# A change to a kernel

A Trainium2 kernel in raw Bass. Each change is traced through the code before it is run; then its result is given, and at the end why.

## The inputs

The reference program's inputs, by name, type and shape:

~~~text
x: float32 [6250, 256]
src: int32 [100000]
dst: int32 [100000]
L0_gnn_W: float32 [4, 64, 256]
L0_gnn_att: float32 [4, 128]
L0_mix_Wqkv: float32 [256, 768]
L0_mix_Wout: float32 [256, 256]
L0_mix_gamma: float32 [256]
L0_ffn_W_gat: float32 [256, 16]
L0_ffn_att_src: float32 [4, 4]
L0_ffn_att_dst: float32 [4, 4]
L0_ffn_b_gat: float32 [16]
L0_ffn_ln_gamma: float32 [16]
L0_ffn_ln_beta: float32 [16]
L0_ffn_W1: float32 [4, 256, 512]
L0_ffn_b1: float32 [4, 512]
L0_ffn_W2: float32 [4, 512, 256]
L0_ffn_b2: float32 [4, 256]
L0_ffn_edge_index: int32 [2, 131072]
~~~

## The kernel

This version passes the check below. Parts that the changes do not touch are left out, as marked.

~~~python
from contextlib import ExitStack
import concourse.bass as bass
from concourse import mybir
P = 128
N = 6250
NT = (N + P - 1) // P
NPAD = NT * P
LAST = N - (NT - 1) * P
D = 256
H = 4
EPS = 1e-5
NEG = -1.0e30
NOWHERE = 1 << 20
HIS = 64
MIX_HEADS, MIX_DIM = 8, 32
# ... lines 16 to 20 left out
I32 = mybir.dt.int32
ALU = mybir.AluOpType
ACT = mybir.ActivationFunctionType
AX = mybir.AxisListType.X
class Graph:
    def __init__(self, name, edges, width, chunk, cols, slope):
        self.name, self.edges, self.width, self.chunk, self.cols, self.slope = name, edges, width, chunk, cols, slope
        self.per_head = cols // H
        self.chunks = width // chunk
        self.row = cols + H
        self.state = cols + 2 * H
        assert width % chunk == 0 and self.chunks % 2 == 0 and P * width >= edges
GNN = Graph("gnn", 100000, 784, 14, 256, 0.01)
FFN = Graph("ffn", 131072, 1024, 16, 16, 0.2)
SORT_BLOCKS = P
SORT_TILES = FFN.width // P
PUT_TILES = 2
def first(i):
    return isinstance(i, int) and i == 0
def in_pairs(eng, count, step):
    for s in range(2):
        step(s, 0, s)
    with eng.Fori(1, count // 2) as i:
        for s in range(2):
            step(i * 2 + s, i, s)
    if count % 2:
        step(count - 1, count // 2, 0)
def tile_rows(t):
    return LAST if isinstance(t, int) and t == NT - 1 else P
def heads(ap, per_head):
    return ap.unsqueeze(2).to_broadcast([P, H, per_head])
class Kernel:
    def __init__(self, nc, io):
        self.nc, self.io = nc, io
        self.keep = ExitStack()
        self.scratch, self.sems = {}, {}
        self.part = "all"
    def sb(self, stack, name, shape, dt=F32):
        return stack.enter_context(self.nc.sbuf_tensor(f"{self.part}_{name}", list(shape), dt))
    def several(self, stack, name, *shapes):
        sizes = [1] * len(shapes)
        for n, shape in enumerate(shapes):
            for d in shape[1:]:
                sizes[n] *= d
        whole, at, views = self.sb(stack, name, [P, sum(sizes)]), 0, []
        for shape, size in zip(shapes, sizes):
            view = whole[0:shape[0], at:at + size]
            if len(shape) == 3:
                view = view.rearrange("p (a b) -> p a b", b=shape[2])
            elif len(shape) == 4:
                view = view.rearrange("p (a b c) -> p a b c", b=shape[2], c=shape[3])
            views.append(view)
            at += size
        return views
    def ps(self, stack, name, shape, dt=F32):
        return stack.enter_context(self.nc.psum_tensor(f"{self.part}_{name}", list(shape), dt))
    def sem(self, stack, name):
        sem = self.nc.alloc_semaphore(f"{self.part}_{name}")
# ... lines 79 to 89 left out
        return t
    def setup(self):
        nc, io, keep = self.nc, self.io, self.keep
        self.ident = self.sb(keep, "ident", [P, P])
        self.ones = self.sb(keep, "ones", [P, P])
# ... lines 95 to 102 stand in the diff
        self.row_dram = {"gnn": self.dram("gnn_rows", [NPAD, GNN.row]), "ffn": self.dram("ffn_rows", [NPAD, FFN.row])}
        self.qkv_dram = self.dram("qkv", [NPAD, 3 * D])
        self.seg_dram = {g.name: self.dram(f"seg_{g.name}", [P * g.width, 1 + H]) for g in (GNN, FFN)}
        self.state_dram = {g.name: self.dram(f"state_{g.name}", [P * g.width, g.state]) for g in (GNN, FFN)}
        self.carry_dram = {g.name: self.dram(f"carry_{g.name}", [P, g.state]) for g in (GNN, FFN)}
        self.lo_dram = self.dram("dst_lo", [P, FFN.width], I32)
        self.sorted_dram = self.dram("sorted_src", [P * FFN.width, 1], I32)
        self.kmax = self.sb(keep, "kmax", [P, D])
        ident, ones, below = self.ident, self.ones, self.below
        with ExitStack() as here:
            block = here.enter_context(nc.Block())
            @block.gpsimd
            def _(pool):
                pool.memset(ident[:, :], 0.0)
                pool.memset(ones[:, :], 1.0)
                pool.drain()
                pool.affine_select(out=ident[:, :], in_=ident[:, :], compare_op=ALU.not_equal, fill=1.0,
                                   base=0, pattern=[[-1, P]], channel_multiplier=1)
                pool.affine_select(out=below[:, :], in_=ones[:, :], compare_op=ALU.is_gt, fill=0.0,
                                   base=0, pattern=[[1, P]], channel_multiplier=-1)
            @block.vector
# ... lines 124 to 131 stand in the diff
        X = self.X
        with ExitStack() as here:
            cleared, loaded = self.sem(here, "cleared"), self.sem(here, "loaded")
            block = here.enter_context(nc.Block())
            @block.vector
            def _(dve):
                dve.memset(X[:, NT - 1, :], 0.0).then_inc(cleared, 1)
            @block.sync
            def _(sp):
                sp.dma_start(X[:, 0:NT - 1, :], x[0:(NT - 1) * P, :].rearrange("(t p) d -> p t d", p=P)).then_inc(loaded, 16)
                sp.wait_ge(cleared, 1)
                sp.dma_start(X[0:LAST, NT - 1, :], x[(NT - 1) * P:N, :]).then_inc(loaded, 16)
                sp.wait_ge(loaded, 32)
    def segments(self, g, dst):
        nc = self.nc
        W = g.width
        U = 16
        groups = W // U
        with ExitStack() as here:
# ... lines 151 to 171 left out
            padded, loaded, iota_made = self.sem(here, "padded"), self.sem(here, "dst_loaded"), self.sem(here, "iota_made")
# ... lines 173 to 203 left out
                def step(n, i, s):
                    pe.wait_ge(hot, n + 1)
                    for u in range(U):
                        mm = pe.matmul(hist[:, :], oh_lo[:, s, u, :], oh_hi[:, s, u, :],
                                       start=(first(n) and u == 0), stop=False, skip_group_check=True)
                    mm.then_inc(counted, 1)
# ... lines 210 to 227 left out
                def step(n, i, s):
                    if not first(i):
                        dve.wait_ge(counted, n - 1)
                    for out, part, size in ((oh_lo, lo, P), (oh_hi, hi, HIS)):
                        ins = dve.tensor_tensor(out[:, s, :, :], iota[:, 0:size].unsqueeze(1).to_broadcast([P, U, size]),
                                                part[:, bass.ds(n * U, U)].unsqueeze(2).to_broadcast([P, U, size]),
                                                ALU.is_equal)
                    ins.then_inc(hot, 1)
# ... lines 236 to 322 left out
    def project(self):
        nc, io = self.nc, self.io
        ident, ones = self.ident, self.ones
        kmax = self.kmax
        with ExitStack() as here:
# ... lines 328 to 376 left out
            def _(pe):
# ... lines 378 to 387 left out
                def step(t, i, s):
# ... lines 389 to 391 left out
                    for k in range(2):
                        mm = pe.transpose(tp[:, s, k * P:(k + 1) * P], xn[:, s, k * P:(k + 1) * P], ident[:, :])
# ... lines 394 to 402 left out
                    for k in range(2):
                        mm = pe.matmul(pv[:, s, 0:D], xt[:, s, k, :], wqkv[:, k, 2 * D:3 * D], start=(k == 0), stop=(k == 1))
# ... lines 405 to 407 left out
                for k in range(2):
                    mm = pe.transpose(tp[:, k, 0:P], km[:, k * P:(k + 1) * P], ident[:, :])
# ... lines 410 to 412 left out
                for k in range(2):
                    mm = pe.matmul(pz[:, 0, k * P:(k + 1) * P], ones[:, :], kdiag[:, k, :], start=True, stop=True)
                mm.then_inc(k_spread, 1)
            @block.scalar
            def _(act):
# ... lines 418 to 422 left out
                def step(t, i, s):
                    act.wait_ge(turned, t + 1)
                    if not first(i):
                        act.wait_ge(projected, t - 1)
                    act.activation(xt[:, s, :, :].rearrange("p k n -> p (k n)"), tp[:, s, 0:D], ACT.Copy).then_inc(xt_ready, 1)
                    act.wait_ge(projected, t + 1)
                    if not first(i):
                        act.wait_ge(z_out[s], i * 16)
                        act.wait_ge(qkv_out[s], i * 16)
                    act.activation(z_row[:, s, :], pz[:, s, 0:D + 2 * H], ACT.Copy)
                    act.activation(self.ed["gnn"][:, bass.ds(t, 1), :].rearrange("p a h -> p (a h)"),
                                   pz[:, s, D + H:D + 2 * H], ACT.Copy)
                    act.activation(qkv[:, s, 2 * D:3 * D], pv[:, s, 0:D], ACT.Copy).then_inc(z_evac, 1)
                in_pairs(act, NT, step)
            @block.vector
            def _(dve):
                dve.memset(att[:, :, :], 0.0).then_inc(att_clear, 1)
                dve.memset(km[:, :], NEG)
                def step(t, i, s):
                    if not first(i):
                        dve.wait_ge(turned, t - 1)
                    dve.tensor_scalar(xn[:, s, :], self.X[:, bass.ds(t, 1), :].rearrange("p a d -> p (a d)"),
                                      mean[:, bass.ds(t, 1)], rstd[:, bass.ds(t, 1)], ALU.subtract, ALU.mult) \
                       .then_inc(xn_ready, 1)
                    dve.drain()
                    dve.wait_ge(projected, t + 1)
                    if not first(i):
                        dve.wait_ge(qkv_out[s], i * 16)
                    rows = tile_rows(t)
                    dve.tensor_tensor(km[0:rows, :], km[0:rows, :], pqk[0:rows, s, D:2 * D], ALU.max)
                    dve.tensor_copy(qkv[:, s, 0:2 * D], pqk[:, s, :]).then_inc(qk_evac, 1)
# ... lines 454 to 456 left out
                dve.wait_ge(k_turned, 1)
                dve.tensor_reduce(kcol[:, :], tp[:, :, 0:P], AX, ALU.max)
                dve.drain()
                for k in range(2):
                    ins = dve.tensor_scalar(kdiag[:, k, :], ident[:, :], kcol[:, k:k + 1], None, ALU.mult)
# ... lines 462 to 476 stand in the diff
                [P, 2, P],
# ... lines 478 to 493 stand in the diff
            names = ("w_loaded", "shifted", "k_exp", "summed", "ctx_ready", "cw_made", "cw_ready", "q_shifted", "q_exp",
                     "q_ready", "q_turned", "qt_ready", "mixed", "mix_evac", "var_ready", "std_ready")
            (w_loaded, shifted, k_exp, summed, ctx_ready, cw_made, cw_ready, q_shifted, q_exp,
             q_ready, q_turned, qt_ready, mixed, mix_evac, var_ready, std_ready) = (self.sem(here, n) for n in names)
# ... lines 498 to 565 stand in the diff
            def _(dve):
                dve.memset(eps[:, :], EPS)
                dve.memset(bmask[:, :], 0.0)
                dve.drain()
# ... lines 570 to 582 stand in the diff
                ins.then_inc(ctx_ready, 1)
                dve.drain()
                dve.wait_ge(cw_made, 1)
# ... lines 586 to 636 stand in the diff
        W, T = FFN.width, SORT_TILES
        ident = self.ident
        dst, src = io["L0_ffn_edge_index"][1, :], io["L0_ffn_edge_index"][0, :]
        flat = "p a b -> p (a b)"
        self.dcol, self.src_lo, self.src_hi = self.several(stack, "columns", [P, T, P], [P, T, P], [P, T, P])
        self.lo, self.hi = self.sb(stack, "lo", [P, T, P], BF16), self.sb(stack, "hi", [P, T, P], BF16)
        dcol, src_lo, src_hi, lo, hi = self.dcol, self.src_lo, self.src_hi, self.lo, self.hi
        with ExitStack() as here:
# ... lines 645 to 656 left out
            def _(pe):
                for n in range(2):
                    pe.wait_ge(raw_ready, n + 1)
                    for j in range(T):
                        mm = pe.transpose(tp[:, j // 4, (j % 4) * P:(j % 4 + 1) * P], rawf[:, j * P:(j + 1) * P], ident[:, :])
                    mm.then_inc(raw_turned, 1)
# ... lines 663 to 690 left out
    def sort_parts(self, stack):
        nc, io = self.nc, self.io
        W, T = FFN.width, SORT_TILES
# ... lines 694 to 697 left out
        (oht, intra, slot, to_p, to_w, free_sb, looked) = self.several(
            stack, "sort_small",
            [P, 2, W],
            [P, 2, T],
            [P, 2, T],
            [P, PUT_TILES],
# ... lines 704 to 710 left out
        S, Q = T - PUT_TILES, PUT_TILES
# ... lines 712 to 715 left out
        at = self.ps(stack, "at", [P, 2, T, HIS])
# ... lines 717 to 821 left out
    def starts(self, g, stack):
        nc = self.nc
        W = g.width
        ident, ones = self.ident, self.ones
# ... lines 826 to 903 left out
    def chunk_parts(self, g, stack, fin, finm):
        W, T, C, R, S, K = g.width, g.chunk, g.cols, g.row, g.state, g.per_head
        neg, ed, src = self.neg, self.ed_edge, self.edge_src[g.name]
        idx = self.sb(stack, "idx", [P, 2, T], I32)
        (e, m, dl, pm, w, r) = self.several(
            stack, "chunk_parts",
            [P, H, T],
            [P, 2, H, T + 1],
            [P, H, T + 1],
            [P, H, T],
            [P, H, T],
            [P, C + H, T + 1])
        got = self.sb(stack, "got", [P, 2, T, R])
        y = self.sb(stack, "y", [P, 2, C + H, T + 1])
        rows = self.sb(stack, "rows", [P, 2, T, S])
# ... lines 919 to 1001 left out
        C, S, K = g.cols, g.state, g.per_head
        ident, ones, whole_neg, carry_dram = self.ident, self.ones, self.whole_neg, self.carry_dram[g.name]
# ... lines 1004 to 1235 left out
    def ffn_and_experts(self, fin, finm, xt_all):
        nc, io = self.nc, self.io
        FT = HIDDEN // P
        B = FFN_BLOCK
        HALF = B * P // 2
# ... lines 1241 to 1244 left out
        with ExitStack() as here:
# ... lines 1246 to 1281 left out
                def step(b, e, q):
                    edge.sp_store(sp, q * 2, 0)
                    edge.sp_store(sp, q * 2 + 1, 1)
                    sp.wait_ge(out_used, q * B + B)
                    sp.dma_start(by_tile[:, bass.ds(b * B, B), e, :], yrow[:, e % 2, :, :]).then_inc(y_out[e % 2], 16)
# ... lines 1287 to 1324 left out
                def step(b, e, q):
                    chunk(q * 2, q, 0)
                    if not begun(q, e):
                        act.wait_ge(out_made, q * B)
                    for f in range(FT):
                        for half in range(2):
                            n = f * 2 + half
                            act.wait_ge(hid_made, q * EH + (n + 1))
                            act.activation(hid[:, f, half * HALF:(half + 1) * HALF], ph[:, n % 4, 0:HALF],
                                           ACT.Gelu, bias=b1[:, e, f:f + 1]).then_inc(hid_ready, 1)
                    chunk(q * 2 + 1, q, 1)
# ... lines 1336 to 1340 left out
            def _(dve):
# ... lines 1342 to 1346 left out
                def step(b, e, q):
                    chunk(q * 2, q, 0)
                    chunk(q * 2 + 1, q, 1)
                    if not (isinstance(q, int) and q < 2):
                        dve.wait_ge(y_out[e % 2], (b * (EXPERTS // 2) + e // 2) * 16)
                    for t in range(B):
                        dve.wait_ge(out_made, q * B + (t + 1))
                        dve.tensor_copy(yrow[:, e % 2, t, :], po[:, (e * B + t) % 4, 0:D]).then_inc(out_used, 1)
# ... lines 1355 to 1359 left out
    def combine(self, gate, out):
        nc = self.nc
        B = FFN_BLOCK
        blocks = NT // B
        with ExitStack() as here:
            x, y = self.sb(here, "x", [P, 2, B, D]), self.sb(here, "y", [P, 2, B, EXPERTS, D])
            ready = self.sem(here, "ready")
            loaded, stored = [self.sem(here, f"loaded{s}") for s in range(2)], [self.sem(here, f"stored{s}") for s in range(2)]
# ... lines 1368 to 1371 left out
            def _(sp):
                for b in range(blocks):
# ... lines 1374 to 1376 left out
                    tiles = slice(b * B, (b + 1) * B)
                    sp.dma_start(x[:, s, :, :], x_view[:, tiles, :]).then_inc(loaded[s], 16)
                    sp.dma_start(y[:, s, :, :, :].rearrange("p t e d -> p t (e d)"), y_view[:, tiles, :]).then_inc(loaded[s], 16)
            @block.scalar
            def _(act):
                for b in range(blocks):
                    s = b % 2
                    act.wait_ge(ready, b + 1)
# ... lines 1385 to 1388 left out
                act.dma_start(out[(NT - 1) * P:N, :], x[0:LAST, s, B - 1, :]).then_inc(stored[s], 16)
# ... lines 1390 to 1392 left out
            def _(dve):
                for b in range(blocks):
                    s = b % 2
                    dve.wait_ge(loaded[s], 32 * (b // 2) + 32)
                    for e in range(EXPERTS):
                        for t in range(B):
                            ins = dve.scalar_tensor_tensor(x[:, s, t, :], y[:, s, t, e, :], gate[:, b * B + t, e:e + 1],
                                                           x[:, s, t, :], ALU.mult, ALU.add)
                        if e < EXPERTS - 1:
                            dve.drain()
                    ins.then_inc(ready, 1)
# ... lines 1404 to 1421 stand in the diff
            block = here.enter_context(nc.Block())
# ... lines 1423 to 1501 stand in the diff
        ident = self.ident
        with ExitStack() as here:
            mean, rstd = self.norm_stats(here)
            att = self.sb(here, "att", [C, 2 * H])
            w = self.sb(here, "w_ffn", [P, 2, C + 2 * H])
            wt = self.sb(here, "w_turned_sb", [C, 2, P])
            (xn, xt, rows, own) = self.several(
# ... lines 1509 to 1521 left out
            def _(sp):
                sp.dma_start(w[:, :, 0:C], io["L0_ffn_W_gat"].rearrange("(k p) c -> p k c", p=P)).then_inc(w_loaded, 16)
                sp.wait_ge(att_clear, 1)
                for side, name in enumerate(("L0_ffn_att_src", "L0_ffn_att_dst")):
                    for h in range(H):
                        sp.dma_start(att[h * EXPERTS:(h + 1) * EXPERTS, side * H + h:side * H + h + 1],
                                     io[name][h, :].rearrange("(e a) -> e a", a=1)).then_inc(w_loaded, 16)
                sp.wait_ge(w_loaded, 144)
                def store(t, i, s):
                    sp.wait_ge(evac, t + 1)
                    sp.dma_start(self.row_dram["ffn"][bass.ds(t * P, P), :], rows[:, s, 0:FFN.row]).then_inc(stored[s], 16)
# ... lines 1533 to 1536 left out
            def _(pe):
                pe.wait_ge(w_loaded, 144)
                for k in range(2):
                    mm = pe.transpose(tp[0:C, k, 0:P], w[:, k, 0:C], ident[:, :])
                mm.then_inc(w_turned, 1)
                pe.wait_ge(wt_ready, 1)
                for k in range(2):
                    mm = pe.matmul(pw[:, k * 2 * H:(k + 1) * 2 * H], wt[:, k, :], att[:, :], start=True, stop=True)
                mm.then_inc(w_made, 1)
                pe.wait_ge(w_ready, 1)
                def step(t, i, s):
                    pe.wait_ge(xn_ready, t + 1)
                    if not first(i):
                        pe.wait_ge(xt_ready, t - 1)
                    for k in range(2):
                        mm = pe.transpose(tp[:, s, k * P:(k + 1) * P], xn[:, s, k * P:(k + 1) * P], ident[:, :])
                    mm.then_inc(turned, 1)
                    pe.wait_ge(xt_ready, t + 1)
                    if not first(i):
                        pe.wait_ge(evac, t - 1)
                    for k in range(2):
                        mm = pe.matmul(pz[:, s, 0:C + 2 * H], xt[:, s, k, :], w[:, k, :], start=(k == 0), stop=(k == 1))
                    mm.then_inc(projected, 1)
                in_pairs(pe, NT, step)
            @block.scalar
            def _(act):
# ... lines 1563 to 1570 left out
                def step(t, i, s):
# ... lines 1572 to 1589 left out
                def step(t, i, s):
                    if not first(i):
                        dve.wait_ge(turned, t - 1)
                    dve.tensor_scalar(xn[:, s, :], self.X[:, bass.ds(t, 1), :].rearrange("p a d -> p (a d)"),
                                      mean[:, bass.ds(t, 1)], rstd[:, bass.ds(t, 1)], ALU.subtract, ALU.mult) \
                       .then_inc(xn_ready, 1)
# ... lines 1596 to 1600 left out
    def route(self, agg, gate):
        nc, io = self.nc, self.io
        C = FFN.cols
# ... lines 1604 to 1677 left out
    def store_x(self):
        nc = self.nc
        with ExitStack() as here:
# ... lines 1681 to 1683 left out
            def _(sp):
                sp.dma_start(self.x1_dram.rearrange("(t p) d -> p t d", p=P), self.X[:, :, :]).then_inc(stored, 16)
                sp.wait_ge(stored, 16)
    def run(self, out):
        def begin(part):
            self.part = part
        with self.keep:
# ... lines 1691 to 1711 left out
            with ExitStack() as later:
                own_h, own_m, agg, gate = self.several(
# ... lines 1714 to 1716 left out
                    [P, NT, FFN.cols],
                    [P, NT, EXPERTS])
                begin("ffn")
                xt_all = self.sb(later, "xt_all", [P, 2, NPAD])
                with ExitStack() as with_x:
# ... lines 1722 to 1728 stand in the diff
                    self.project_ffn(own_h, own_m, xt_all)
                    begin("x_stored")
                    self.store_x()
                with ExitStack() as mine:
                    begin("starts_ffn")
                    self.starts(FFN, mine)
# ... lines 1735 to 1748 left out
def kernel(**inputs):
# ... lines 1750 to 1755 left out
    for name in _INS:
        a = _np.ascontiguousarray(inputs[name])
        arrays[f"in_{name}_dram"] = a
        io[name] = nc.dram_tensor(f"in_{name}_dram", a.shape, _mybir.dt.from_np(a.dtype), kind="ExternalInput").ap()
# ... lines 1760 to 1763 left out
~~~

## The check

Each version is built for the chip and then run in the instruction-level simulator with its race detector on. The run must end, and the outputs must be finite and agree with the reference within bounds. A version can fail by a data race, a semaphore race, a deadlock, NaN or inf, wrong values, a read of memory that it has not written, or a refusal by the build. The simulator fills memory that was never written with NaN and refuses most reads of bytes that still belong to an earlier tile.

## Change 1, to the kernel above

~~~diff
--- before.py
+++ after.py
@@ -95,8 +95,8 @@
         self.below = self.sb(keep, "below", [P, P])
         self.ed = {g.name: self.sb(keep, f"ed_{g.name}", [P, NT, H]) for g in (GNN, FFN)}
         self.seg_at = {g.name: self.sb(keep, f"seg_at_{g.name}", [P, NT + 1], I32) for g in (GNN, FFN)}
-        self.end_at = {g.name: self.sb(keep, f"end_at_{g.name}", [P, NT + 1], I32) for g in (GNN, FFN)}
-        self.carry_at = {g.name: self.sb(keep, f"carry_at_{g.name}", [P, NT + 1], I32) for g in (GNN, FFN)}
+        self.end_at = {g.name: self.sb(keep, f"end_at_{g.name}", [P, NT + 7], I32) for g in (GNN, FFN)}
+        self.carry_at = {g.name: self.sb(keep, f"carry_at_{g.name}", [P, NT + 7], I32) for g in (GNN, FFN)}
         self.base_ffn = self.sb(keep, "base_ffn", [P, HIS])
         self.edge_src = {g.name: self.sb(keep, f"src_{g.name}", [P, g.width + 2 * g.chunk], I32)
                          for g in (GNN, FFN)}
@@ -124,8 +124,8 @@
             def _(dve):
                 for g in (GNN, FFN):
                     dve.memset(self.edge_src[g.name][:, :], 0)
-                    dve.memset(self.end_at[g.name][:, NT:NT + 1], NOWHERE)
-                    dve.memset(self.carry_at[g.name][:, NT:NT + 1], NOWHERE)
+                    dve.memset(self.end_at[g.name][:, NT:NT + 7], NOWHERE)
+                    dve.memset(self.carry_at[g.name][:, NT:NT + 7], NOWHERE)
     def load_x(self, stack):
         nc, x = self.nc, self.io["x"]
         self.X = self.sb(stack, "X", [P, NT, D])
@@ -462,15 +462,19 @@
                 ins.then_inc(k_diag, 1)
                 dve.wait_ge(k_spread, 1)
                 dve.tensor_copy(kmax[:, :], pz[:, 0, 0:D])
-    def mix(self):
+    def mix(self, room):
         nc, io = self.nc, self.io
         ident, ones, kmax = self.ident, self.ones, self.kmax
         SCALE = MIX_DIM ** -0.5
+        G = 7
+        groups = NT // G
+        assert groups * G == NT
+        out = room.rearrange("p k n -> p (k n)").rearrange("p (t d) -> p t d", d=D)
         with ExitStack() as here:
-            (kv, ke, wout, gamma, bmask, ctx, rden, cw, q, qe, qt, mx, sm, st, mv, mv1, std, eps) = self.several(
+            (loaded, made, wout, gamma, bmask, ctx, rden, cw, qt, mx, sm, st, mv, mv7, std, eps) = self.several(
                 here, "mix_parts",
-                [P, 2, 2 * D],
-                [P, 2, D],
+                [P, 2, G * 2 * D],
+                [P, 2, G * D],
                 [P, 2, D],
                 [P, D],
                 [P, P],
@@ -478,16 +482,13 @@
                 [P, 2],
                 [P, 2, D],
                 [P, 2, D],
-                [P, 2, D],
-                [P, 2, D],
-                [P, 2, MIX_HEADS],
-                [P, 2, MIX_HEADS],
-                [P, 6],
+                [P, 2, G * MIX_HEADS],
+                [P, 2, G * MIX_HEADS],
+                [P, G, 6],
                 [P, NT, 2],
-                [P, 2],
+                [P, G, 2],
                 [P, NT],
                 [P, 1])
-            out = self.sb(here, "mix_out", [P, NT, D])
             pc = [self.ps(here, f"pc{j}", [P, 512]) for j in range(2)]
             pd = [self.ps(here, f"pd{j}", [P, 512]) for j in range(2)]
             pt, pm = self.ps(here, "pt", [P, 2, 512]), self.ps(here, "pm", [P, 2, 512])
@@ -498,68 +499,98 @@
             kv_in = [self.sem(here, f"kv_in{s}") for s in range(2)]
             q_in = [self.sem(here, f"q_in{s}") for s in range(2)]
             block = here.enter_context(nc.Block())
+            def kv(s):
+                return loaded[:, s, :].rearrange("p (t d) -> p t d", d=2 * D)
+            def tiles(tensor, s):
+                return tensor[:, s, :].rearrange("p (t d) -> p t d", d=D)
+            def q(s):
+                return loaded[:, s, 0:G * D]
+            def rows_of(g):
+                return bass.ds(g * (G * P), G * P)
+            def row(tensor, t):
+                return tensor[:, bass.ds(t, 1), :].rearrange("p a d -> p (a d)")
             @block.sync
             def _(sp):
                 sp.dma_start(wout[:, :, :], io["L0_mix_Wout"].rearrange("(k p) c -> p k c", p=P)).then_inc(w_loaded, 16)
                 sp.dma_start(gamma[:, :], io["L0_mix_gamma"].partition_broadcast(P)).then_inc(w_loaded, 16)
-                def load_kv(t, i, s):
+                def load_kv(g, i, s):
                     if not first(i):
-                        sp.wait_ge(summed, t - 1)
-                    sp.dma_start(kv[:, s, :], self.qkv_dram[bass.ds(t * P, P), D:3 * D]).then_inc(kv_in[s], 16)
-                in_pairs(sp, NT, load_kv)
-                def load_q(t, i, s):
-                    if not first(i):
-                        sp.wait_ge(q_shifted, t - 1)
-                    sp.dma_start(q[:, s, :], self.qkv_dram[bass.ds(t * P, P), 0:D]).then_inc(q_in[s], 16)
-                in_pairs(sp, NT, load_q)
+                        sp.wait_ge(summed, g - 1)
+                    sp.dma_start(kv(s), self.qkv_dram[rows_of(g), D:3 * D].rearrange("(t p) d -> p t d", p=P)) \
+                      .then_inc(kv_in[s], 16)
+                in_pairs(sp, groups, load_kv)
+                def load_q(g, i, s):
+                    if first(i):
+                        sp.wait_ge(summed, groups - 1 + (groups - 1 + s) % 2)
+                    else:
+                        sp.wait_ge(q_shifted, g - 1)
+                    sp.dma_start(tiles(loaded[:, :, 0:G * D], s), self.qkv_dram[rows_of(g), 0:D]
+                                 .rearrange("(t p) d -> p t d", p=P)).then_inc(q_in[s], 16)
+                in_pairs(sp, groups, load_q)
             @block.tensor
             def _(pe):
-                def context(t, i, s):
-                    rows = tile_rows(t)
-                    pe.wait_ge(k_exp, t + 1)
-                    head, tail = first(i) and s == 0, isinstance(t, int) and t == NT - 1
-                    for j in range(2):
-                        cols = slice(j * P, (j + 1) * P)
-                        pe.matmul(pc[j][:, 0:P], kv[0:rows, s, D + j * P:D + (j + 1) * P], ke[0:rows, s, cols],
-                                  start=head, stop=tail, skip_group_check=True)
-                        mm = pe.matmul(pd[j][:, 0:1], ke[0:rows, s, cols], ones[0:rows, 0:1], start=head, stop=tail,
-                                       skip_group_check=True)
+                def context(g, i, s):
+                    pe.wait_ge(k_exp, g + 1)
+                    for u in range(G):
+                        head = first(g) and u == 0
+                        tail = isinstance(g, int) and g == groups - 1 and u == G - 1
+                        rows = LAST if tail else P
+                        for j in range(2):
+                            cols = slice(j * P, (j + 1) * P)
+                            pe.matmul(pc[j][:, 0:P], kv(s)[0:rows, u, D + j * P:D + (j + 1) * P], tiles(made, s)[0:rows, u, cols],
+                                      start=head, stop=tail, skip_group_check=True)
+                            mm = pe.matmul(pd[j][:, 0:1], tiles(made, s)[0:rows, u, cols], ones[0:rows, 0:1],
+                                           start=head, stop=tail, skip_group_check=True)
                     mm.then_inc(summed, 1)
-                in_pairs(pe, NT, context)
+                in_pairs(pe, groups, context)
                 pe.wait_ge(w_loaded, 32)
                 pe.wait_ge(ctx_ready, 1)
                 for j in range(2):
                     mm = pe.matmul(pm[:, j, 0:D], ctx[:, j, :], wout[:, j, :], start=True, stop=True)
                 mm.then_inc(cw_made, 1)
                 pe.wait_ge(cw_ready, 1)
-                def rows_out(t, i, s):
-                    pe.wait_ge(q_ready, t + 1)
-                    if not first(i):
-                        pe.wait_ge(qt_ready, t - 1)
-                    for j in range(2):
-                        mm = pe.transpose(pt[:, s, j * P:(j + 1) * P], qe[:, s, j * P:(j + 1) * P], ident[:, :])
-                    mm.then_inc(q_turned, 1)
-                    pe.wait_ge(qt_ready, t + 1)
-                    if not first(i):
-                        pe.wait_ge(mix_evac, t - 1)
-                    for j in range(2):
-                        mm = pe.matmul(pm[:, s, 0:D], qt[:, s, j * P:(j + 1) * P], cw[:, j, :], start=(j == 0), stop=(j == 1))
-                    mm.then_inc(mixed, 1)
-                in_pairs(pe, NT, rows_out)
+                def rows_out(g, i, s):
+                    def turn(u):
+                        for j in range(2):
+                            mm = pe.transpose(pt[:, (s + u) % 2, j * P:(j + 1) * P], tiles(made, s)[:, u, j * P:(j + 1) * P],
+                                              ident[:, :])
+                        mm.then_inc(q_turned, 1)
+                    pe.wait_ge(q_ready, g + 1)
+                    turn(0)
+                    for u in range(G):
+                        t, slot = g * G + u, (s + u) % 2
+                        if u < G - 1:
+                            turn(u + 1)
+                        pe.wait_ge(qt_ready, t + 1)
+                        if not (first(g) and u < 2):
+                            pe.wait_ge(mix_evac, t - 1)
+                        for j in range(2):
+                            mm = pe.matmul(pm[:, slot, 0:D], qt[:, slot, j * P:(j + 1) * P], cw[:, j, :],
+                                           start=(j == 0), stop=(j == 1))
+                        mm.then_inc(mixed, 1)
+                in_pairs(pe, groups, rows_out)
             @block.scalar
             def _(act):
-                def exp_k(t, i, s):
-                    act.wait_ge(shifted, t + 1)
-                    act.activation(ke[:, s, :], ke[:, s, :], ACT.Exp).then_inc(k_exp, 1)
-                in_pairs(act, NT, exp_k)
-                def step(t, i, s):
-                    act.wait_ge(q_shifted, t + 1)
-                    act.activation(qe[:, s, :], qe[:, s, :], ACT.Exp).then_inc(q_exp, 1)
-                    act.wait_ge(q_turned, t + 1)
-                    if not first(i):
-                        act.wait_ge(mixed, t - 1)
-                    act.activation(qt[:, s, :], pt[:, s, 0:D], ACT.Copy).then_inc(qt_ready, 1)
-                in_pairs(act, NT, step)
+                def exp_k(g, i, s):
+                    act.wait_ge(shifted, g + 1)
+                    act.activation(made[:, s, :], made[:, s, :], ACT.Exp).then_inc(k_exp, 1)
+                in_pairs(act, groups, exp_k)
+                def copies(g, s):
+                    for u in range(G):
+                        t, slot = g * G + u, (s + u) % 2
+                        act.wait_ge(q_turned, t + 1)
+                        if not (first(g) and u < 2):
+                            act.wait_ge(mixed, t - 1)
+                        act.activation(qt[:, slot, :], pt[:, slot, 0:D], ACT.Copy).then_inc(qt_ready, 1)
+                        act.wait_ge(mixed, t + 1)
+                        act.activation(row(out, t), pm[:, slot, 0:D], ACT.Copy).then_inc(mix_evac, 1)
+                def step(g, i, s):
+                    act.wait_ge(q_shifted, g + 1)
+                    act.activation(made[:, s, :], made[:, s, :], ACT.Exp).then_inc(q_exp, 1)
+                    if not first(g):
+                        copies(g - 1, 1 - s)
+                in_pairs(act, groups, step)
+                copies(groups - 1, (groups - 1) % 2)
                 act.wait_ge(var_ready, 1)
                 act.activation(std[:, :], mv[:, :, 1], ACT.Sqrt, bias=eps[:, 0:1]).then_inc(std_ready, 1)
             @block.vector
@@ -570,13 +601,14 @@
                 for a in range(P // MIX_DIM):
                     b = slice(a * MIX_DIM, (a + 1) * MIX_DIM)
                     dve.memset(bmask[b, b], 1.0)
-                def shift_k(t, i, s):
+                def shift_k(g, i, s):
                     dve.wait_ge(kv_in[s], i * 16 + 16)
                     if not first(i):
-                        dve.wait_ge(summed, t - 1)
-                    dve.tensor_tensor(ke[:, s, :], kv[:, s, 0:D], kmax[:, :], ALU.subtract).then_inc(shifted, 1)
-                in_pairs(dve, NT, shift_k)
-                dve.wait_ge(summed, NT)
+                        dve.wait_ge(summed, g - 1)
+                    dve.tensor_tensor(tiles(made, s), kv(s)[:, :, 0:D], kmax[:, :].unsqueeze(1).to_broadcast([P, G, D]),
+                                      ALU.subtract).then_inc(shifted, 1)
+                in_pairs(dve, groups, shift_k)
+                dve.wait_ge(summed, groups)
                 for j in range(2):
                     dve.tensor_tensor(ctx[:, j, :], pc[j][:, 0:P], bmask[:, :], ALU.mult)
                     ins = dve.reciprocal(rden[:, j:j + 1], pd[j][:, 0:1])
@@ -586,51 +618,61 @@
                 for j in range(2):
                     ins = dve.tensor_scalar(cw[:, j, :], pm[:, j, 0:D], rden[:, j:j + 1], SCALE, ALU.mult, ALU.mult)
                 ins.then_inc(cw_ready, 1)
-                dve.wait_ge(w_loaded, 32)
                 def by_head(ap):
                     return ap.rearrange("p (h d) -> p h d", d=MIX_DIM)
                 def each(ap):
-                    return ap.unsqueeze(2).to_broadcast([P, MIX_HEADS, MIX_DIM])
-                def step(t, i, s):
+                    return ap.unsqueeze(2).to_broadcast([P, G * MIX_HEADS, MIX_DIM])
+                def shift_q(g, i, s):
                     dve.wait_ge(q_in[s], i * 16 + 16)
+                    dve.tensor_reduce(mx[:, s, :], by_head(q(s)), AX, ALU.max)
+                    dve.drain()
                     if not first(i):
-                        dve.wait_ge(q_turned, t - 1)
-                    dve.tensor_reduce(mx[:, s, :], by_head(q[:, s, :]), AX, ALU.max)
-                    dve.drain()
-                    dve.tensor_tensor(by_head(qe[:, s, :]), by_head(q[:, s, :]), each(mx[:, s, :]), ALU.subtract) \
+                        dve.wait_ge(q_turned, g * G - G)
+                    dve.tensor_tensor(by_head(made[:, s, :]), by_head(q(s)), each(mx[:, s, :]), ALU.subtract) \
                        .then_inc(q_shifted, 1)
-                    dve.wait_ge(q_exp, t + 1)
-                    dve.tensor_reduce(sm[:, s, :], by_head(qe[:, s, :]), AX, ALU.add)
+                def normalise_q(g, s):
+                    dve.wait_ge(q_exp, g + 1)
+                    dve.tensor_reduce(sm[:, s, :], by_head(made[:, s, :]), AX, ALU.add)
                     dve.drain()
                     dve.reciprocal(sm[:, s, :], sm[:, s, :])
                     dve.drain()
-                    dve.tensor_tensor(by_head(qe[:, s, :]), by_head(qe[:, s, :]), each(sm[:, s, :]), ALU.mult) \
+                    dve.tensor_tensor(by_head(made[:, s, :]), by_head(made[:, s, :]), each(sm[:, s, :]), ALU.mult) \
                        .then_inc(q_ready, 1)
-                    dve.wait_ge(mixed, t + 1)
-                    dve.bn_stats(st[:, :], pm[:, s, 0:D])
-                    dve.tensor_copy(row(out, t), pm[:, s, 0:D]).then_inc(mix_evac, 1)
-                    dve.drain()
-                    dve.bn_aggr(mv1[:, :], st[:, :])
-                    dve.drain()
-                    dve.tensor_copy(row(mv, t), mv1[:, :])
-                    dve.drain()
-                def row(tensor, t):
-                    return tensor[:, bass.ds(t, 1), :].rearrange("p a d -> p (a d)")
-                in_pairs(dve, NT, step)
+                def stats(g):
+                    dve.wait_ge(mix_evac, g * G + G)
+                    for u in range(G):
+                        dve.bn_stats(st[:, u, :], row(out, g * G + u))
+                    dve.drain()
+                    for u in range(G):
+                        dve.bn_aggr(mv7[:, u, :], st[:, u, :])
+                    dve.drain()
+                    dve.tensor_copy(mv[:, bass.ds(g * G, G), :], mv7[:, :, :])
+                    dve.drain()
+                def step(g, i, s):
+                    shift_q(g, i, s)
+                    if not first(g):
+                        normalise_q(g - 1, 1 - s)
+                    if not first(i):
+                        stats(g - 2)
+                in_pairs(dve, groups, step)
+                normalise_q(groups - 1, (groups - 1) % 2)
+                stats(groups - 2)
+                stats(groups - 1)
                 dve.sem_inc(var_ready, 1)
                 dve.wait_ge(std_ready, 1)
                 dve.reciprocal(std[:, :], std[:, :])
-                dve.drain()
-                with dve.Fori(0, NT // 7) as i:
-                    for u in range(7):
-                        t = i * 7 + u
+                dve.wait_ge(w_loaded, 32)
+                dve.drain()
+                with dve.Fori(0, groups) as g:
+                    for u in range(G):
+                        t = g * G + u
                         dve.tensor_scalar(row(out, t), row(out, t), mv[:, bass.ds(t, 1), 0], std[:, bass.ds(t, 1)],
                                           ALU.subtract, ALU.mult)
                     dve.drain()
-                    block7 = out[:, bass.ds(i * 7, 7), :]
-                    dve.tensor_tensor(block7, block7, gamma[:, :].unsqueeze(1).to_broadcast([P, 7, D]), ALU.mult)
-                    dve.drain()
-                    x7 = self.X[:, bass.ds(i * 7, 7), :]
+                    block7 = out[:, bass.ds(g * G, G), :]
+                    dve.tensor_tensor(block7, block7, gamma[:, :].unsqueeze(1).to_broadcast([P, G, D]), ALU.mult)
+                    dve.drain()
+                    x7 = self.X[:, bass.ds(g * G, G), :]
                     dve.tensor_tensor(x7, x7, block7, ALU.add)
     def sort_columns(self, stack):
         nc, io = self.nc, self.io
@@ -1404,18 +1446,21 @@
     def gather_nodes(self, g, own=None, agg=None):
         nc = self.nc
         C, S, K = g.cols, g.state, g.per_head
+        G = 7
+        groups = NT // G
+        assert groups * G == NT
         parts = 2 if own is None else 3
         with ExitStack() as here:
-            idx = self.sb(here, "idx", [P, 2, 2], I32)
-            st = self.sb(here, "st", [P, 2, 2, S])
-            (mstar, d, ya, yb, den, den2) = self.several(
+            idx = self.sb(here, "idx", [P, 2, 2, G], I32)
+            st = self.sb(here, "st", [P, 2, G, 2, S])
+            d = self.sb(here, "d", [P, 2, 3, G, H])
+            (mstar, ya, yb, den, den2) = self.several(
                 here, "node_parts",
-                [P, H],
-                [P, 2, 3, H],
-                [P, C],
-                [P, C],
-                [P, H],
-                [P, 3, H])
+                [P, G, H],
+                [P, G, C],
+                [P, G, C],
+                [P, G, H],
+                [P, G, H])
             names = ("ready", "begun", "shift_ready", "exp_ready")
             ready, begun, shift_ready, exp_ready = (self.sem(here, n) for n in names)
             got = [self.sem(here, f"got{s}") for s in range(2)]
@@ -1423,79 +1468,80 @@
             @block.gpsimd
             def _(pool):
                 bound, bound_c = pool.to_reg(P * g.width - 1), pool.to_reg(P - 1)
-                def gather(t, i, s):
-                    pool.wait_ge(ready, t + 1)
+                def gather(q, i, s):
+                    pool.wait_ge(ready, q + 1)
                     pool.sem_inc(begun, 1)
-                    for n, (table, last) in enumerate(((self.state_dram[g.name], bound), (self.carry_dram[g.name], bound_c))):
-                        pool.indirect_dma_start(out=st[:, s, n, :], out_offset=None, in_=table[:, :],
-                                                in_offset=bass.IndirectOffsetOnAxis(ap=idx[:, s, n:n + 1], axis=0),
-                                                bounds_check=last, oob_is_err=False).then_inc(got[s], 16)
-                in_pairs(pool, NT, gather)
+                    for u in range(G):
+                        for n, (table, last) in enumerate(((self.state_dram[g.name], bound), (self.carry_dram[g.name], bound_c))):
+                            pool.indirect_dma_start(out=st[:, s, u, n, :], out_offset=None, in_=table[:, :],
+                                                    in_offset=bass.IndirectOffsetOnAxis(ap=idx[:, s, n, u:u + 1], axis=0),
+                                                    bounds_check=last, oob_is_err=False).then_inc(got[s], 16)
+                in_pairs(pool, groups, gather)
             @block.scalar
             def _(act):
-                def step(t, i, s):
-                    act.wait_ge(shift_ready, t + 1)
-                    act.activation(d[:, s, 0:parts, :], d[:, s, 0:parts, :], ACT.Exp).then_inc(exp_ready, 1)
-                in_pairs(act, NT, step)
+                def step(q, i, s):
+                    act.wait_ge(shift_ready, q + 1)
+                    flat = d[:, s, 0:parts, :, :].rearrange("p a g h -> p (a g h)")
+                    act.activation(flat, flat, ACT.Exp).then_inc(exp_ready, 1)
+                in_pairs(act, groups, step)
             @block.vector
             def _(dve):
-                def prefill(t, s):
-                    dve.memset(st[:, s, :, 0:C + H], 0.0)
-                    dve.memset(st[:, s, :, C + H:S], NEG)
-                    dve.tensor_copy(idx[:, s, 0:1], self.end_at[g.name][:, bass.ds(t, 1)])
-                    dve.tensor_copy(idx[:, s, 1:2], self.carry_at[g.name][:, bass.ds(t, 1)]).then_inc(ready, 1)
+                def prefill(q, s):
+                    dve.memset(st[:, s, :, :, 0:C + H], 0.0)
+                    dve.memset(st[:, s, :, :, C + H:S], NEG)
+                    dve.tensor_copy(idx[:, s, 0, :], self.end_at[g.name][:, bass.ds(q * G, G)])
+                    dve.tensor_copy(idx[:, s, 1, :], self.carry_at[g.name][:, bass.ds(q * G, G)]).then_inc(ready, 1)
                 prefill(0, 0)
                 prefill(1, 1)
-                def head_view(ap):
-                    return ap.rearrange("p (h k) -> p h k", k=K)
-                def step(t, i, s):
-                    at = bass.ds(t, 1)
-                    dve.drain()
-                    dve.wait_ge(got[s], i * 32 + 32)
-                    m0, m1 = st[:, s, 0, C + H:S], st[:, s, 1, C + H:S]
-                    dve.tensor_tensor(mstar[:, :], m0, m1, ALU.max)
+                def by_head(ap):
+                    return ap.rearrange("p g (h k) -> p g h k", k=K)
+                def over_head(ap):
+                    return ap.unsqueeze(3).to_broadcast([P, G, H, K])
+                def step(q, i, s):
+                    at = bass.ds(q * G, G)
+                    dve.drain()
+                    dve.wait_ge(got[s], (i + 1) * (32 * G))
+                    m0, m1 = st[:, s, :, 0, C + H:S], st[:, s, :, 1, C + H:S]
+                    dve.tensor_tensor(mstar[:, :, :], m0, m1, ALU.max)
                     dve.drain()
                     if own is not None:
-                        own_m = own[1][:, at, :].rearrange("p a h -> p (a h)")
-                        dve.tensor_tensor(mstar[:, :], mstar[:, :], own_m, ALU.max)
+                        own_m = own[1][:, at, :]
+                        dve.tensor_tensor(mstar[:, :, :], mstar[:, :, :], own_m, ALU.max)
                         dve.drain()
-                        dve.tensor_tensor(d[:, s, 2, :], own_m, mstar[:, :], ALU.subtract)
-                    dve.tensor_tensor(d[:, s, 0, :], m0, mstar[:, :], ALU.subtract)
-                    dve.tensor_tensor(d[:, s, 1, :], m1, mstar[:, :], ALU.subtract)
+                        dve.tensor_tensor(d[:, s, 2, :, :], own_m, mstar[:, :, :], ALU.subtract)
+                    dve.tensor_tensor(d[:, s, 0, :, :], m0, mstar[:, :, :], ALU.subtract)
+                    dve.tensor_tensor(d[:, s, 1, :, :], m1, mstar[:, :, :], ALU.subtract)
                     dve.drain()
                     dve.sem_inc(shift_ready, 1)
-                    dve.wait_ge(exp_ready, t + 1)
-                    dve.tensor_tensor(head_view(ya[:, :]), head_view(st[:, s, 0, 0:C]), heads(d[:, s, 0, :], K), ALU.mult)
-                    dve.tensor_tensor(head_view(yb[:, :]), head_view(st[:, s, 1, 0:C]), heads(d[:, s, 1, :], K), ALU.mult)
-                    dve.tensor_tensor(den2[:, 0, :], st[:, s, 0, C:C + H], d[:, s, 0, :], ALU.mult)
-                    dve.tensor_tensor(den2[:, 1, :], st[:, s, 1, C:C + H], d[:, s, 1, :], ALU.mult)
-                    dve.drain()
-                    dve.tensor_tensor(ya[:, :], ya[:, :], yb[:, :], ALU.add)
-                    dve.tensor_tensor(den[:, :], den2[:, 0, :], den2[:, 1, :], ALU.add)
+                    dve.wait_ge(exp_ready, q + 1)
+                    dve.tensor_tensor(by_head(ya[:, :, :]), by_head(st[:, s, :, 0, 0:C]), over_head(d[:, s, 0, :, :]), ALU.mult)
+                    dve.tensor_tensor(by_head(yb[:, :, :]), by_head(st[:, s, :, 1, 0:C]), over_head(d[:, s, 1, :, :]), ALU.mult)
+                    dve.tensor_tensor(den[:, :, :], st[:, s, :, 0, C:C + H], d[:, s, 0, :, :], ALU.mult)
+                    dve.tensor_tensor(den2[:, :, :], st[:, s, :, 1, C:C + H], d[:, s, 1, :, :], ALU.mult)
+                    dve.drain()
+                    if not (isinstance(q, int) and q >= groups - 2):
+                        prefill(q + 2, s)
+                    dve.tensor_tensor(ya[:, :, :], ya[:, :, :], yb[:, :, :], ALU.add)
+                    dve.tensor_tensor(den[:, :, :], den[:, :, :], den2[:, :, :], ALU.add)
                     dve.drain()
                     if own is not None:
-                        own_h = own[0][:, at, :].rearrange("p a c -> p (a c)")
-                        dve.tensor_tensor(head_view(yb[:, :]), head_view(own_h), heads(d[:, s, 2, :], K), ALU.mult)
-                        dve.tensor_tensor(den[:, :], den[:, :], d[:, s, 2, :], ALU.add)
+                        dve.tensor_tensor(by_head(yb[:, :, :]), by_head(own[0][:, at, :]), over_head(d[:, s, 2, :, :]), ALU.mult)
+                        dve.tensor_tensor(den[:, :, :], den[:, :, :], d[:, s, 2, :, :], ALU.add)
                         dve.drain()
-                        dve.tensor_tensor(ya[:, :], ya[:, :], yb[:, :], ALU.add)
-                        dve.tensor_scalar(den[:, :], den[:, :], 1e-16, None, ALU.add)
+                        dve.tensor_tensor(ya[:, :, :], ya[:, :, :], yb[:, :, :], ALU.add)
+                        dve.tensor_scalar(den[:, :, :], den[:, :, :], 1e-16, None, ALU.add)
                     else:
-                        dve.tensor_scalar(den[:, :], den[:, :], 1e-16, None, ALU.max)
-                    dve.drain()
-                    dve.reciprocal(den[:, :], den[:, :])
+                        dve.tensor_scalar(den[:, :, :], den[:, :, :], 1e-16, None, ALU.max)
+                    dve.drain()
+                    dve.reciprocal(den[:, :, :], den[:, :, :])
                     dve.drain()
                     if own is None:
-                        dve.tensor_tensor(head_view(ya[:, :]), head_view(ya[:, :]), heads(den[:, :], K), ALU.mult)
+                        dve.tensor_tensor(by_head(ya[:, :, :]), by_head(ya[:, :, :]), over_head(den[:, :, :]), ALU.mult)
                         dve.drain()
-                        x = self.X[:, at, :].rearrange("p a d -> p (a d)")
-                        dve.tensor_tensor(x, x, ya[:, :], ALU.add)
+                        dve.tensor_tensor(self.X[:, at, :], self.X[:, at, :], ya[:, :, :], ALU.add)
                     else:
-                        dve.tensor_tensor(head_view(agg[:, at, :].rearrange("p a c -> p (a c)")), head_view(ya[:, :]),
-                                          heads(den[:, :], K), ALU.mult)
-                    if not (isinstance(t, int) and t == NT - 1):
-                        prefill(t + 2, s)
-                in_pairs(dve, NT, step)
+                        dve.tensor_tensor(by_head(agg[:, at, :]), by_head(ya[:, :, :]), over_head(den[:, :, :]), ALU.mult)
+                in_pairs(dve, groups, step)
     def project_ffn(self, own_h, own_m, xt_all):
         nc, io = self.nc, self.io
         C = FFN.cols
@@ -1722,7 +1768,7 @@
                     begin("x_again")
                     self.load_x(with_x)
                     begin("mix")
-                    self.mix()
+                    self.mix(xt_all)
                     begin("nodes_gnn")
                     self.gather_nodes(GNN)
                     begin("project_ffn")
~~~

### Trace

1. Hunks in order.
- `end_at`, `carry_at` grow from `NT + 1` to `NT + 7` columns, and the NOWHERE memsets widen with them.
- `mix(self, room)`: `out` becomes a view of `room` (called with `xt_all`). `kv`/`q` share `loaded` [P, 2, 3584], and `ke`/`qe` share `made` [P, 2, 1792]. The small tensors grow by G = 7.
- SP: `load_kv` and `load_q` run per group, with a new first-trip wait on `summed` in `load_q`.
- PE: `context` runs per group. `rows_out` turns one tile ahead, with pt/pm slot `(s + u) % 2`.
- ACT: exp per group. `copies` now evacuates pm into `out` and increments `mix_evac`.
- DVE: `shift_q`, `normalise_q` and `stats` are skewed by group, and the `w_loaded` wait moves down.
- `gather_nodes`: seven tiles per trip, with new shapes for `idx`, `st`, `d`, `ya`, `yb`, `den`. `prefill` moves earlier.
- The call becomes `self.mix(xt_all)`.

2. Constants. NT = 49, LAST = 106, G = 7, groups = 7. `in_pairs(…, 7, …)` gives (0,0,0), (1,0,1), then i = 1, 2 with groups 2 to 5, then (6,3,0). Slot 0 therefore carries groups 0, 2, 4, 6 and slot 1 carries 1, 3, 5.

3. Does the index padding suffice? `prefill(q + 2, s)` is skipped only for an integer q >= 5. Group 5 comes from the Fori with i = 2, so it prefills group 7 and reads columns 49..55. The arrays have 56 columns, set to NOWHERE. `ready` then reaches 8 and Pool waits for at most 7, so no gather uses that prefill.

4. Does `room` fit `out`? `xt_all` is [P, 2, 6272], 12544 elements per partition, which is 49 * 256. The 50176-byte `mix_out` goes away while `loaded` (28672) and `made` (14336) come in. Mix shrinks on balance. In `gather_nodes`, `st` is 2*7*2*264*4 = 59136/2 = 29568 bytes for GNN, and `ya`, `yb` are 7168 each.

5. Correction to the arithmetic of step 4: 2*7*2*264 = 7392 elements, times 4 is 29568 bytes; the figure stands. That scope holds about 45 KB, less than the old mix scope of more than 60 KB beside the same X. Space closes for the GNN call; the FFN call has S = 24 and is small.

6. KV loading. `load_kv` for group 2 does `sp.wait_ge(summed, g - 1)`, that is 1, so context 0 has finished with slot 0. Group 6 waits for `summed` >= 5, so context 4, the previous user of slot 0, is done. `shift_k` on group 6 waits `kv_in[0]` >= 3*16 + 16 = 64, the fourth load of slot 0. The in-place exp and `k_exp` >= 7 follow, then context 6 reads `kv(0)[…, u, D + …]` and `made`, and increments `summed` to 7.

7. Handover from KV to Q on SP: does the first `load_q` wait for the last reader of its slot? The line is `sp.wait_ge(summed, groups - 1 + (groups - 1 + s) % 2)`.
- s = 0: 6 + (6 % 2) = 6.
- s = 1: 6 + (7 % 2) = 7.

The last group in slot 0 is 6, whose context is the seventh increment. The last group in slot 1 is 5, the sixth increment. The required values are 7 for slot 0 and 6 for slot 1; the code has them the other way round.

8. Which bytes does slot 0 expose? `load_q(0)` writes `loaded[:, 0, 0:1792]`. As KV with 512 elements per tile, that is K and V of u = 0, 1, 2 and K and V of half of the span to 3.5 tiles, namely K of u = 3 too. At `summed` = 6, contexts 0..5 are complete and context 6 is not. The group 6 DMA (`load_kv`, issued at `summed` >= 5) may still be writing the same bytes. `shift_k` on group 6 may still be reading K, and PE may be reading V of u = 0..2 for context 6.

9. Does another line order them? SP never waits on `kv_in`. Its next instruction after `load_kv` of group 6 is the wait for 6. The Trainium skill's DMA page says two DMAs on one queue are not ordered in their writes, and that the completion semaphore is the only order an author has. So the two writes to `loaded` slot 0 are unordered unless `summed` implies the first landed. Context 5 reads slot 1 and its chain waits on `kv_in[1]` at 48, and says nothing of `kv_in[0]` at 64. For the readers, `shift_k(6)` runs after `shift_k(5)` in DVE order, but nothing makes `load_q(0)` follow it. Context 6 follows context 5 on PE, and `summed` = 6 is signalled by context 5 before context 6's matmuls. The q write and the V reads are therefore unordered on every schedule.

10. `made` at the same handover: DVE passes `dve.wait_ge(summed, groups)` before `shift_q` writes it. All contexts have ended, and this tensor is safe.

11. Later q loads wait `q_shifted` >= g - 1: group 2 waits 1, so `shift_q(0)` has read slot 0. `shift_q(2)` waits `q_turned` >= 7, all of group 0's transposes, before overwriting `made` slot 0. Group 6 needs 35, groups 0 to 4. These are right.

12. PE/ACT cycle? DVE step 1 normalises group 0, giving `q_ready` 1. ACT step 1 needs `q_shifted` 2, given by `shift_q(1)` before that, then runs `copies(0)`. PE turns u + 1 before waiting for `qt_ready` t + 1. The pt bank it overwrites was released by the preceding tile's `qt_ready` wait. Slot `(s + u) % 2` equals t % 2 as 7g + u has that parity. `mix_evac` >= t - 1 frees pm. ACT waits `mixed` >= t + 1 only after providing `qt_ready`. No cycle.

13. Statistics wait `mix_evac` >= 7g + 7, then read `out` from SBUF; drains sit between bn_stats, bn_aggr and the copy. In the gather, fourteen DMAs per group give 224 on `got[s]`, matching `32 * G`. `prefill(q + 2)` comes after the drain that ends the reads of `st`, and `idx` is free since the gathers completed.

14. Weighing. Step 9 is an unordered DMA write against another DMA's write, DVE reads and PE reads of the same SBUF bytes; the detector sees it on the slot-0 handover before any output exists. Wrong sums of the context could follow from it, but only on some timings and later. Nothing earlier in the changed code fails. The forecast is a data race on `loaded` slot 0 when `load_q(0)` is issued at `summed` = 6.

Verdict before the run: it fails with a data race (chance of passing: 4 in 100).

### Result

The version failed with a data race.

~~~text
RaceCondition: Single-core race (core 0)
WRITE(mix_mix_parts) without proper synchronization with prior op READ(mix_mix_parts) which is DVE instruction #6537, but this WRITE is only synchronized with DVE instructions through #6536. The current op is SDMA packets on HWDGE queue of SP (qSPDynamicHW) engines 0,1,2,3,4,5,6,7,8,9,10,11,12,13,14,15 (#446 on engine 0).
Prior Instruction I-4717 : DVE TensorTensor wait:S[mix_summed]>=5 out=[dt.float32@mix_mix_parts_set+7168:[[13358, 128], [1, 1792]]] in=[dt.float32@mix_mix_parts_set:[[13358, 128], [512, 7], [1, 256]], dt.float32@setup_kmax_set:[[256, 128], [0, 7], [1, 256]]] op=AluOpType.subtract  update:S[mix_shifted]++1
Current Instruction I-3875 :  SP DMACopy wait:S[mix_summed]>=6 out=[dt.float32@mix_mix_parts_set:[[13358, 128], [256, 7], [1, 256]]] in=[dt.float32@qkv_set:[[768, 128], [98304, 7], [1, 256]]] queue=qSPDynamicHW mode=Copy oob_is_err=True cce_op=AluOpType.bypass single_packet=False ant_dge_precooked=True  update:S[mix_q_in0]+=16
~~~

## Trying a fix

Steps 7 to 9 found it. I-3875 is `load_q(0)` behind `mix_summed` >= 6; DVE #6537 (I-4717, wait 5) is group 6's `shift_k` reading slot 0, and #6536 is as far as order reaches. The handover must wait for 7 on slot 0 and 6 on slot 1.

~~~diff
--- before.py
+++ after.py
@@ -522,5 +522,5 @@
                 def load_q(g, i, s):
                     if first(i):
-                        sp.wait_ge(summed, groups - 1 + (groups - 1 + s) % 2)
+                        sp.wait_ge(summed, groups - (groups - 1 + s) % 2)
                     else:
                         sp.wait_ge(q_shifted, g - 1)
~~~

The count becomes 7 - 0 = 7 for slot 0 and 7 - 1 = 6 for slot 1. Context 6 follows `k_exp`, `shifted` and `kv_in[0]`, so its increment covers the DMA write and both engines' reads. No deadlock arises: all seven contexts run without any q load. No tensor grows. The remaining risk is a fault that the race hid in the skewed q pass or in `gather_nodes`, including unprinted uses of the widened index arrays; the printed waits recount cleanly. Chance of passing: 88 in 100.

The patched version passed the check.

The run confirms that the swapped counts were the only fault the check finds here; the patched version was not run on a chip. The patch cures the fault: each wait asks for its own slot's last context, though SP issues in program order, so the first q load of slot 1 also comes after the wait for 7. It gives up only the unsafe overlap of the first q load with group 6, and every other line of the change stays. No other printed place needs mending.

## Why change 1 failed

The deciding rule comes from the code: a slot of `loaded` may take q only after the context that last reads K/V from that slot, and with an odd number of groups the last context of all, that of group 6, reads slot 0. The passing kernel had separate `kv` and `q` tensors, which protected it.

A chip can be harmed: the Trainium skill's overview says engines run in parallel and synchronize only through semaphores, so q may overwrite K or V still being read (not run).

The trace in hindsight. The forecast was right, and steps 7 to 9 decided it. Recounted: group 6 waits for `kv_in[0]` at 64, group 5 for `kv_in[1]` at 48; 1792 elements span 3.5 tiles of 512; the gather counts 14 × 16 = 224 per group. The message settles the DVE read. The PE reads of V and the unfinished K/V load of group 6, also named in steps 8 and 9, are not in the message, but follow from the same code; the patched version orders both, since the seventh `summed` comes after them. The pass also bears out steps 10 to 13 as far as the check reaches.

To carry over. When two double-buffered phases are merged into one buffer, list for each slot the last group that uses it and check that the first load of the new phase waits for at least that group's count, with an odd number of groups worked out by hand.
